# A change to a kernel

A Trainium2 kernel in Tile for eight cores. Each change is traced through the code before it is run; then its result is given, and at the end why.

## The inputs

From the reference program:

~~~python
kernel_name = 'mk_recurrent_d2_jaxref_r8_0e0e1d'
~~~

The reference program's inputs, by name, type and shape, before any split over the cores:

~~~text
L0_attn_x: bfloat16 [4, 1024, 128]
L0_attn_Wk: bfloat16 [128, 128]
L0_attn_Wq: bfloat16 [128, 128]
L0_attn_Wv: bfloat16 [128, 128]
L0_attn_Wa: bfloat16 [128, 128]
L0_attn_Wb: bfloat16 [128, 128]
L0_ffn_w1_w: bfloat16 [512, 128]
L0_ffn_w1_s: bfloat16 [512]
L0_ffn_w2_w: bfloat16 [512, 128]
L0_ffn_w2_s: bfloat16 [512]
L0_ffn_h1_w: bfloat16 [512, 512]
L0_ffn_h1_s: bfloat16 [512]
L0_ffn_h2_w: bfloat16 [512, 512]
L0_ffn_h2_s: bfloat16 [512]
L0_ffn_w3_w: bfloat16 [128, 512]
L0_ffn_w3_s: bfloat16 [128]
L1_attn_Wq: bfloat16 [128, 512]
L1_attn_bq: bfloat16 [512]
L1_attn_Wk: bfloat16 [128, 512]
L1_attn_bk: bfloat16 [512]
L1_attn_Wv: bfloat16 [128, 512]
L1_attn_bv: bfloat16 [512]
L1_attn_Wo: bfloat16 [512, 128]
L1_attn_bo: bfloat16 [128]
L1_attn_alpha: bfloat16 [8, 64]
L1_attn_aug_param: bfloat16 [1, 8, 64]
L1_attn_ln_scale: bfloat16 [128]
L1_attn_ln_bias: bfloat16 [128]
L1_ffn_W_qkv: bfloat16 [128, 384]
L1_ffn_b_qkv: bfloat16 [384]
L1_ffn_W_gate: bfloat16 [128, 8]
L1_ffn_b_gate: bfloat16 [8]
L1_ffn_W_experts: bfloat16 [8, 128, 128]
L1_ffn_b_experts: bfloat16 [8, 128]
~~~

## The kernel

This version passes the check below.

~~~python
from contextlib import ExitStack
import concourse.tile as tile
import concourse.bass as bass
from concourse import mybir
from concourse.libnrt import PhysicalAddress, get_dma_mask_from_physical, logical_to_physical_core_id
from concourse.kernels.custom_comms.operand import DstId, remote_transfer
AF = mybir.ActivationFunctionType
ALU = mybir.AluOpType
AX = mybir.AxisListType
ENG = mybir.EngineType
F32 = mybir.dt.float32
BF = mybir.dt.bfloat16
I32 = mybir.dt.int32
U32 = mybir.dt.uint32
UNSAFE = 4096.0 * 8.0
PIECES = (((0, 1), (0, 1, 2, 3)), ((2,), (1, 3)), ((2, 3), (0, 2)), ((3,), (1, 3)))
def input_shard_spec():
    return {"L0_attn_x": (("core_a", "core_b"), "hbm", None)}
def kernel(tc, ins, outs):
    nc = tc.nc
    V, S, G, T = nc.vector, nc.scalar, nc.gpsimd, nc.tensor
    out = outs[0].rearrange("b s d -> (b s) d").rearrange("(r p) d -> p r d", p=128)
    x = ins["L0_attn_x"]
    def bc(ap, shape):
        return ap.to_broadcast(shape)
    with tc.sbuf_pool(name="cst", bufs=1) as cp, tc.sbuf_pool(name="wrk", bufs=2) as wp, \
            ExitStack() as l0x, tc.psum_pool(name="ps", bufs=3) as ps, \
            tc.psum_pool(name="pm", bufs=2) as pmp:
        def sb(name, shape, dt=BF):
            return cp.tile(shape, dt, name=name)
        l0p = l0x.enter_context(tc.sbuf_pool(name="l0", bufs=1))
        def sb0(name, shape, dt=BF):
            return l0p.tile(shape, dt, name=name)
        def psS():
            return ps.tile([128, 2, 512], F32, name="psS", tag="S")
        keep = [0]
        def psm(shape=(128, 512), dt=F32):
            pm = pmp.tile(list(shape), dt, name="psm", tag="m")
            for _ in range(keep[0]):
                T.matmul(pm[:], wz[:, 0:128], wz[:], start=True, stop=True)
            keep[0] = 0
            return pm
        def W(n, f, *a):
            def go():
                keep[0] = n
                f(*a)
            return go
        xin = sb("xin", [128, 4, 128])
        nc.sync.dma_start(out=xin[:], in_=x[0].rearrange("(t p) d -> p t d", t=4))
        wz = sb("wz", [128, 512])
        V.memset(wz[:], 0.0)
        eps0 = sb("eps0", [128, 1], F32)
        V.memset(eps0[:], 1e-5)
        junk = sb("junk", [128, 4], F32)
        def load(eng, name, shape, src, dt=BF, mk=sb):
            t = mk("w_" + name, shape, dt)
            eng.dma_start(out=t[:], in_=src)
            return t
        r4 = "(p c) i -> p c i"
        w1n = load(S, "w1", [128, 4, 128], ins["L0_ffn_w1_w"].rearrange(r4, c=4), mk=sb0)
        w2n = load(S, "w2", [128, 4, 128], ins["L0_ffn_w2_w"].rearrange(r4, c=4), mk=sb0)
        wq0 = load(nc.sync, "wq0", [128, 128], ins["L0_attn_Wq"][:, :], mk=sb0)
        wa0 = load(nc.sync, "wa0", [128, 128], ins["L0_attn_Wa"][:, :], mk=sb0)
        wk0 = load(nc.sync, "wk0", [128, 128], ins["L0_attn_Wk"][:, :], mk=sb0)
        wb0 = load(nc.sync, "wb0", [128, 128], ins["L0_attn_Wb"][:, :], mk=sb0)
        h1n = load(nc.sync, "h1", [128, 4, 512], ins["L0_ffn_h1_w"].rearrange(r4, c=4), mk=sb0)
        scb = sb("scb", [128, 5, 4])
        for k, nm in enumerate(["w1_s", "w2_s", "h1_s", "h2_s"]):
            nc.sync.dma_start(out=scb[:, k, :], in_=ins["L0_ffn_" + nm].rearrange("(p c) -> p c", c=4))
        wv0 = load(nc.sync, "wv0", [128, 128], ins["L0_attn_Wv"][:, :], mk=sb0)
        h2n = load(nc.sync, "h2", [128, 4, 512], ins["L0_ffn_h2_w"].rearrange(r4, c=4), mk=sb0)
        w3n = load(nc.sync, "w3", [128, 512], ins["L0_ffn_w3_w"][:, :], mk=sb0)
        nc.sync.dma_start(out=scb[:, 4, 0:1], in_=ins["L0_ffn_w3_s"].rearrange("(p c) -> p c", c=1))
        wqkv = load(nc.sync, "wqkv", [128, 384], ins["L1_ffn_W_qkv"][:, :])
        rows = sb("rows", [1, 640])
        R_BQKV, R_BG, R_BO = 0, 384, 512
        for off, src in [(R_BQKV, ins["L1_ffn_b_qkv"]), (R_BG, ins["L1_ffn_b_gate"]), (R_BO, ins["L1_attn_bo"])]:
            n = src.shape[0]
            nc.sync.dma_start(out=rows[0:1, off:off + n], in_=src[None, :])
        pcb = sb("pcb", [128, 5, 4])
        for k, src in enumerate([ins["L1_attn_bq"], ins["L1_attn_bk"], ins["L1_attn_bv"]]):
            nc.sync.dma_start(out=pcb[:, k, :], in_=src.rearrange("(p c) -> p c", c=4))
        nc.sync.dma_start(out=pcb[:, 3, :], in_=ins["L1_attn_alpha"].rearrange("h d -> (h d)").rearrange("(p c) -> p c", c=4))
        nc.sync.dma_start(out=pcb[:, 4, :], in_=ins["L1_attn_aug_param"].rearrange("o h d -> (o h d)").rearrange("(p c) -> p c", c=4))
        wq1 = load(nc.sync, "wq1", [128, 512], ins["L1_attn_Wq"][:, :])
        wk1 = load(nc.sync, "wk1", [128, 512], ins["L1_attn_Wk"][:, :])
        wv1 = load(nc.sync, "wv1", [128, 512], ins["L1_attn_Wv"][:, :])
        alb = sb("alb", [128, 512])
        nc.sync.dma_start(out=alb[:], in_=ins["L1_attn_alpha"].rearrange("h d -> (h d)")[None, :].to_broadcast([128, 512]))
        wg = load(nc.sync, "wg", [128, 8], ins["L1_ffn_W_gate"][:, :])
        we = load(nc.sync, "we", [128, 8, 128], ins["L1_ffn_W_experts"].rearrange("e d f -> d e f"))
        wo = load(nc.sync, "wo", [128, 4, 128], ins["L1_attn_Wo"].rearrange(r4, c=4))
        bexp = sb("bexp", [128, 128])
        G.memset(bexp[:].bitcast(F32), 0.0)
        nc.sync.dma_start(out=bexp[0:8, :], in_=ins["L1_ffn_b_experts"][:, :])
        lnb = sb("lnb", [128, 256])
        nc.sync.dma_start(out=lnb[:, 0:128], in_=ins["L1_attn_ln_scale"][None, :].to_broadcast([128, 128]))
        nc.sync.dma_start(out=lnb[:, 128:256], in_=ins["L1_attn_ln_bias"][None, :].to_broadcast([128, 128]))
        ident = sb("ident", [128, 128])
        G.memset(ident[:], 1.0)
        G.affine_select(out=ident[:], in_=ident[:], compare_op=ALU.is_equal, fill=0.0, base=0, pattern=[[-1, 128]], channel_multiplier=1)
        ones = sb("ones", [128, 128])
        G.memset(ones[:], 1.0)
        u = sb0("u", [128, 8, 129])
        G.memset(u[:, :, 128:129], 2.0)
        mhalf = sb("mhalf", [128, 4], F32)
        G.memset(mhalf[:], -0.5)
        zer4 = sb("zer4", [128, 4], F32)
        G.memset(zer4[:], 0.0)
        wpad = sb("wpad", [128, 2, 16, 32])
        G.memset(wpad[:].bitcast(F32), 0.0)
        brow = sb("brow", [1, 2, 16, 32])
        G.memset(brow[:].bitcast(F32), 0.0)
        vpad = sb("vpad", [128, 8, 16, 32])
        G.memset(vpad[:].bitcast(F32), 0.0)
        G.memset(vpad[:, :, :, 8:9], 1.0)
        ind = sb("ind", [128, 8])
        G.memset(ind[:], 0.125)
        G.affine_select(out=ind[:], in_=ind[:], compare_op=ALU.is_ge, fill=0.0, base=0, pattern=[[-16, 8]], channel_multiplier=1)
        G.affine_select(out=ind[:], in_=ind[:], compare_op=ALU.is_ge, fill=0.0, base=15, pattern=[[16, 8]], channel_multiplier=-1)
        indT = sb("indT", [128, 128])
        G.memset(indT[:], 1.0)
        G.affine_select(out=indT[:], in_=indT[:], compare_op=ALU.is_ge, fill=0.0, base=0, pattern=[[1, 128]], channel_multiplier=-16)
        G.affine_select(out=indT[:], in_=indT[:], compare_op=ALU.is_ge, fill=0.0, base=15, pattern=[[-1, 128]], channel_multiplier=16)
        sel = sb("sel", [128, 8, 128])
        G.memset(sel[:], 1.0)
        G.affine_select(out=sel[:], in_=sel[:], compare_op=ALU.is_equal, fill=0.0, base=0, pattern=[[-1, 8], [0, 128]], channel_multiplier=1)
        iota = sb("iota", [128, 4, 8], F32)
        G.iota(iota[:], pattern=[[0, 4], [1, 8]], base=0, channel_multiplier=0, allow_small_or_imprecise_dtypes=True)
        e0 = sb("e0", [128, 128])
        G.memset(e0[:].bitcast(F32), 0.0)
        G.memset(e0[0:1, :], 1.0)
        atcT = sb("atcT", [128, 2, 512])
        G.memset(atcT[:].bitcast(F32), 0.0)
        rowp = sb("rowp", [128, 264])
        G.memset(rowp[:].bitcast(F32), 0.0)
        dp32 = sb("dp32", [128, 4, 512], F32)
        dpow = sb("dpow", [128, 4, 512])
        wv1s = sb("wv1s", [128, 512])
        woh = sb("woh", [128, 4, 128])
        lsb = sb("lsb", [128, 256], F32)
        peerN = sb("peerN", [128, 512])
        peerT = sb("peerT", [128, 512])
        sin = sb("sin", [128, 4], F32)
        gath = [sb(f"gath{i}", [128, 8, len(ts), 32 * len(gs)]) for i, (gs, ts) in enumerate(PIECES)]
        def evac(eng, dst, src):
            if eng is V:
                V.tensor_copy(dst, src)
            else:
                S.copy(dst, src)
        def transp(dst, blocks, eng):
            pt = psm((128, len(blocks), 128), BF)
            for k, b in enumerate(blocks):
                T.transpose(pt[:, k, :], b, ident[:])
            evac(eng, dst, pt[:])
        with tc.collective(replica_groups=[list(range(8))], shared_outs=[peerN[:], peerT[:], sin[:]] + [t[:] for t in gath], sems=3 + len(PIECES)) as cc:
            sem_n, sem_x, sem_s = cc.sems[0:3]
            sem_g = cc.sems[3:]
            def arms(engines=(ENG.Pool,), n=128):
                for arm in tc.SwitchCoreId(list(engines), n=n):
                    r = arm.logical % 8
                    base = arm.logical % 128 - r
                    odd = arm.node_id_4 & 1 if n == 512 else 0
                    def to(k, arm=arm, base=base, odd=odd):
                        ph = logical_to_physical_core_id(base + k, odd, trn_type="TRN2")
                        pa = PhysicalAddress.from_phys(ph)
                        return [DstId(rid=arm.pa.rid, pnc=pa.pnc)], get_dma_mask_from_physical(arm.pa.phys % 128, ph)
                    yield r, to
            def swap(src, dst, sem):
                for r, to in arms():
                    d, m = to(r ^ 1)
                    cc.remote_dma_fused([remote_transfer(dst_ids=d, dma_engine_mask=m, remote_sem=sem.sem, src=src(r), dst=dst[:])])
                cc.wait_inc(sem, 16, acquire=[dst[:]])
            mx = ExitStack()
            mx.enter_context(tc.manual_schedule(engines={ENG.PE, ENG.Activation, ENG.DVE}))
            wt = psS()
            for k in range(6):
                T.matmul(wt[:, k % 2, :], wz[:, 0:128], wz[:], start=True, stop=True)
            S.activation(junk[:, 0:1], eps0[:], AF.Sqrt)
            def ln_stats(src, st, mv):
                for t in range(4):
                    V.bn_stats(st[:, t, :], src(t))
                for t in range(4):
                    V.bn_aggr(mv[:, t, :], st[:, t, :])
            def small(n):
                return sb("st" + n, [128, 4, 6], F32), sb("mv" + n, [128, 4, 2], F32), sb("rs" + n, [128, 4], F32), sb("nmr" + n, [128, 4], F32)
            xn0 = sb0("xn0", [128, 4, 128])
            xnT = sb("xnT", [128, 512])
            st, mv, rs, nmr = small("0")
            ln_stats(lambda t: xin[:, t, :], st, mv)
            S.activation(rs[:], mv[:, :, 1], AF.Sqrt, bias=eps0[:])
            V.reciprocal(rs[:], rs[:])
            for t in range(4):
                V.tensor_scalar(xn0[:, t, :], xin[:, t, :], mv[:, t, 0:1], rs[:, t:t + 1], ALU.subtract, ALU.mult)
            w1T = sb0("w1T", [128, 4, 128])
            w2T = sb0("w2T", [128, 4, 128])
            wbT = sb0("wbT", [128, 128])
            h1T = sb0("h1T", [128, 4, 512])
            h2T = sb0("h2T", [128, 4, 512])
            pw1 = ps.tile([128, 16, 128], BF, name="pw1", tag="S")
            pw2 = ps.tile([128, 16, 128], BF, name="pw2", tag="S")
            for c in range(4):
                T.transpose(pw1[:, c, :], w1n[:, c, :], ident[:])
            T.matmul(wt[:, 0, 0:128], wa0[:], wq0[:], start=True, stop=True)
            S.copy(w1T[:], pw1[:, 0:4, :])
            bT = sb0("bT", [128, 128])
            S.copy(bT[:], wt[:, 0, 0:128])
            S.activation(junk[:, 1:2], eps0[:], AF.Silu)
            for c in range(4):
                T.transpose(pw2[:, c, :], w2n[:, c, :], ident[:])
            T.matmul(wt[:, 1, 0:128], bT[:], wk0[:], start=True, stop=True)
            pm = psm((128, 4, 128), BF)
            for t in range(4):
                T.transpose(pm[:, t, :], xn0[:, t, :], ident[:])
            T.transpose(pw1[:, 4, :], wb0[:], ident[:])
            V.tensor_copy(w2T[:], pw2[:, 0:4, :])
            V.tensor_copy(xnT[:].rearrange("d (t p) -> d t p", t=4), pm[:])
            swap(lambda r: xnT[:], peerN, sem_n)
            amat = sb0("amat", [128, 128])
            S.copy(amat[:], wt[:, 1, 0:128])
            S.copy(wbT[:], pw1[:, 4, :])
            h0 = sb0("h0", [128, 4, 512])
            pas = {}
            def ffn1_mm(c):
                pas[c] = psS()
                T.matmul(pas[c][:, 0, :], w1T[:, c, :], xnT[:], start=True, stop=True)
                T.matmul(pas[c][:, 1, :], w2T[:, c, :], xnT[:], start=True, stop=True)
            sas = {}
            def ffn1_act(c):
                sas[c] = wp.tile([128, 512], F32, name="sa", tag="sa")
                S.activation(sas[c][:], pas[c][:, 0, :], AF.Silu, scale=scf[:, 0, c:c + 1])
            def ffn1_mul(c):
                V.scalar_tensor_tensor(h0[:, c, :], pas[c][:, 1, :], scf[:, 1, c:c + 1], sas[c][:], ALU.mult, ALU.mult)
            def wtr(wn, wT, c, eng):
                transp(wT[:, c, :].rearrange("p (o f) -> p o f", o=4), [wn[:, o, c::4] for o in range(4)], eng)
            scf = sb("scf", [128, 6, 4], F32)
            V.tensor_copy(scf[:, 0:4, :], scb[:, 0:4, :])
            w3sc = sb0("w3sc", [128, 1], F32)
            G.tensor_copy(w3sc[:], scb[:, 4, 0:1])
            wtr(h1n, h1T, 0, S)
            ffn1_mm(0)
            wtr(h1n, h1T, 1, V)
            ffn1_mm(1)
            ffn1_act(0)
            ffn1_mul(0)
            pt_ = psm()
            T.matmul(pt_[:], amat[:], xnT[:], start=True, stop=True)
            tT = sb0("tT", [128, 512])
            ffn1_act(1)
            wtr(h1n, h1T, 2, V)
            S.copy(tT[:], pt_[:])
            ffn1_mm(2)
            ffn1_mul(1)
            ffn1_act(2)
            ffn1_mul(2)
            ffn1_mm(3)
            ffn1_act(3)
            pm = psm()
            T.matmul(pm[:, 0:128], wv0[:], wbT[:], start=True, stop=True)
            wvb = sb0("wvb", [128, 128])
            S.copy(wvb[:], pm[:, 0:128])
            wtr(h1n, h1T, 3, S)
            S.activation(junk[:, 2:3], eps0[:], AF.Exp)
            pcf = sb("pcf", [128, 5, 4], F32)
            G.tensor_copy(pcf[:], pcb[:])
            dec = sb("dec", [128, 4], F32)
            halvesN = (xnT, peerN)
            es, prs = {}, []
            def score_mm(t):
                e = es[t] = psS()
                for j in range(2):
                    T.matmul(e[:, j, :], tT[:, t * 128:(t + 1) * 128], halvesN[j][:], start=True, stop=True)
            nms = {}
            def score_max(t):
                nms[t] = wp.tile([128, 1], F32, name="nm", tag="nm")
                V.tensor_reduce(nms[t][:], es[t][:].rearrange("p a b -> p (a b)"), AX.X, ALU.max, negate=True)
            def score_exp(t):
                pr = sb0(f"pr{t}", [128, 1024])
                S.activation(pr[:], es[t][:].rearrange("p a b -> p (a b)"), AF.Exp, bias=nms[t][:])
                prs.append(pr)
            def u_half(hh, eng):
                pm = psm((128, 4, 128))
                for t in range(4):
                    T.matmul(pm[:, t, :], halvesN[hh][:, t * 128:(t + 1) * 128], wvb[:], start=True, stop=True)
                evac(eng, u[:, hh * 4:hh * 4 + 4, 0:128], pm[:])
            hps = []
            def hidden_mm(pa, half, js=(0, 1)):
                for j in js:
                    co = 2 * half + j
                    for c in range(4):
                        T.matmul(pa[:, j, :], h1T[:, c, co * 128:(co + 1) * 128], h0[:, c, :], start=(c == 0), stop=(c == 3))
            def hidden_act(h, pa, half, k):
                for j in range(2):
                    co = 2 * half + j
                    S.activation(h[:, co, :], pa[:, j, :], AF.Gelu, scale=scf[:, k, co:co + 1])
            hA = sb0("hA", [128, 4, 512])
            hB = sb0("hB", [128, 4, 512])
            sraw = sb0("sraw", [128, 4, 128], F32)
            prTs, prP, sos = {}, {}, {}
            def attn_T(t):
                prP[t] = psm((128, 8, 128), BF)
                for k in range(8):
                    T.transpose(prP[t][:, k, :], prs[t][:, k * 128:(k + 1) * 128], ident[:])
            def attn_ev(t):
                prTs[t] = sb0(f"prT{t}", [128, 8, 128])
                V.tensor_copy(prTs[t][:], prP[t][:])
            def attn_out(t):
                sos[t] = psm((128, 129))
                for k in range(8):
                    T.matmul(sos[t][:], prTs[t][:, k, :], u[:, k, :], start=(k == 0), stop=(k == 7))
            def attn_rec(t):
                ri = wp.tile([128, 1], F32, name="ri", tag="ri")
                V.reciprocal(ri[:], sos[t][:, 128:129])
                return ri
            def attn_nrm(t):
                attn_scl(t, attn_rec(t))
            def attn_scl(t, ri):
                V.tensor_scalar(sraw[:, t, :], sos[t][:, 0:128], ri[:], None, ALU.mult)
            score_mm(0)
            ffn1_mul(3)
            score_max(0)
            score_mm(1)
            score_exp(0)
            score_max(1)
            u_half(0, V)
            wtr(h2n, h2T, 0, V)
            pha = psS()
            hidden_mm(pha, 0)
            score_exp(1)
            def mk_dpow(n):
                G.tensor_tensor(dp32[:, :, n:2 * n], dp32[:, :, 0:n], bc(dp32[:, :, n - 1:n], [128, 4, n]), ALU.mult)
            score_mm(2)
            score_max(2)
            wtr(h2n, h2T, 1, S)
            u_half(1, S)
            G.tensor_copy(wpad[:, :, :, 0:8], wqkv[:, 0:256].rearrange("p (s h d) -> p s h d", s=2, d=8))
            G.tensor_copy(brow[:, :, :, 0:8], rows[0:1, 0:256].rearrange("p (s h d) -> p s h d", s=2, d=8))
            G.memset(brow[:, 1, :, 8:9], 1.0)
            wsq = sb("wsq", [128, 256])
            G.tensor_tensor(wsq[:], wqkv[:, 0:256], wqkv[:, 0:256], ALU.mult)
            bsq = sb("bsq", [1, 256], F32)
            G.tensor_tensor(bsq[:], rows[0:1, 0:256], rows[0:1, 0:256], ALU.mult)
            S.activation(dec[:], pcf[:, 3, :], AF.Tanh, scale=0.5)
            omd = sb("omd", [128, 4], F32)
            G.tensor_scalar(omd[:], dec[:], -1.0, 1.0, ALU.mult, ALU.add)
            G.tensor_tensor(pcf[:, 2, :], pcf[:, 2, :], omd[:], ALU.mult)
            G.tensor_scalar(dec[:], dec[:], 0.5, 0.5, ALU.mult, ALU.add)
            haug = sb("haug", [128, 4], F32)
            G.tensor_scalar(haug[:], pcf[:, 4, :], 0.5, 0.0, ALU.mult, ALU.add)
            G.tensor_copy(rowp[0:1, 0:128], rows[0:1, R_BO:R_BO + 128])
            G.tensor_copy(rowp[0:1, 128:256], rows[0:1, 256:384])
            G.tensor_copy(rowp[0:1, 256:264], rows[0:1, R_BG:R_BG + 8])
            w3s = sb0("w3s", [128, 512])
            G.tensor_scalar(w3s[:], w3n[:], w3sc[:], 0.0, ALU.mult, ALU.add)
            G.tensor_scalar(woh[:], wo[:], 0.5, 0.0, ALU.mult, ALU.add)
            G.tensor_scalar(lsb[:], lnb[:], 0.5, 0.0, ALU.mult, ALU.add)
            score_exp(2)
            score_mm(3)
            score_max(3)
            score_exp(3)
            S.activation(junk[:, 3:4], eps0[:], AF.Gelu)
            wtr(h2n, h2T, 2, V)
            attn_T(0)
            attn_ev(0)
            hidden_act(hA, pha, 0, 2)
            phb = psS()
            hidden_mm(phb, 1, (0,))
            pmp_ = psm()
            for k in range(8):
                T.matmul(pmp_[:, k:k + 1], brow[0:1].rearrange("p s h d -> p (s h d)")[:, k * 128:(k + 1) * 128], ones[0:1, 0:1], start=True, stop=True)
            T.matmul(pmp_[0:1, 256:512], ones[:, 0:1], wsq[:], start=True, stop=True)
            bpad = sb("bpad", [128, 8], F32)
            isq8 = 8.0 ** -0.5
            mrow = sb("mrow", [128, 3, 512], F32)
            nrm = sb("nrm", [1, 64], F32)
            flag = sb("flag", [1, 1], I32)
            bmx = sb("bmx", [1, 1], F32)
            V.tensor_copy(bpad[:], pmp_[:, 0:8])
            V.tensor_reduce(nrm[:, 32:64], bsq[:].rearrange("p (h d) -> p h d", d=8), AX.X, ALU.add)
            V.tensor_reduce(nrm[:, 0:32], pmp_[0:1, 256:512].rearrange("p (h d) -> p h d", d=8), AX.X, ALU.add)
            G.tensor_scalar(bpad[:, 0:4], bpad[:, 0:4], isq8, 0.0, ALU.mult, ALU.add)
            G.tensor_scalar(nrm[:, 0:32], nrm[:, 0:32], 162.0, 0.0, ALU.mult, ALU.add)
            G.tensor_scalar(nrm[:, 32:64], nrm[:, 32:64], 5.1, 0.0, ALU.mult, ALU.add)
            G.tensor_tensor(nrm[:, 0:32], nrm[:, 0:32], nrm[:, 32:64], ALU.add)
            G.tensor_tensor(nrm[:, 0:16], nrm[:, 0:16], nrm[:, 16:32], ALU.mult)
            G.tensor_copy(mrow[:], bc(bpad[:, 1:4][:, :, None], [128, 3, 512]))
            hidden_mm(phb, 1, (1,))
            hidden_act(hA, phb, 1, 2)
            wtr(h2n, h2T, 3, V)
            arow = sb0("arow", [128, 512], F32)
            S.activation(arow[:], alb[:], AF.Tanh, scale=-0.5)
            G.tensor_scalar(arow[:], arow[:], 1.0, 1.0, ALU.mult, ALU.add)
            G.tensor_tensor(wv1s[:], arow[:], wv1[:], ALU.mult)
            G.tensor_copy(dp32[:, :, 0], dec[:])
            for n in range(8):
                mk_dpow(2 ** n)
            w3T = sb0("w3T", [128, 4, 128])
            attn_out(0)
            attn_T(1)
            attn_nrm(0)
            attn_ev(1)
            hsl = [slice(0, 2), slice(2, 4)]
            gth = sb0("gth", [128, 4, 128], F32)
            sg = sb0("sg", [128, 4, 128], F32)
            x1 = sb("x1", [128, 4, 128], F32)
            xn1 = sb("xn1", [128, 4, 128])
            xT = sb("xT", [128, 512])
            st1, mv1, rs1, _ = small("1")
            pbs, gps = {}, []
            def hb_mm(a_, bk):
                pb = psS()
                pbs[a_, bk] = pb
                for c in ((0, 1, 2), (3,)):
                    for j in range(2):
                        for c_ in c:
                            co = 2 * bk + j
                            T.matmul(pb[:, j, 0:256], h2T[:, c_, co * 128:(co + 1) * 128], hA[:, c_, a_ * 256:(a_ + 1) * 256], start=(c_ == 0), stop=(c_ == 3))
            def hb_act(a_, bk):
                for j in range(2):
                    co = 2 * bk + j
                    S.activation(hB[:, co, a_ * 256:(a_ + 1) * 256], pbs[a_, bk][:, j, 0:256], AF.Gelu, scale=scf[:, 3, co:co + 1])
            def g_mm(a_):
                gps.append(psS()[:, :, 0:128])
                for c in range(4):
                    for t in range(2):
                        tt = 2 * a_ + t
                        T.matmul(gps[a_][:, t, :], hB[:, c, tt * 128:(tt + 1) * 128], w3T[:, c, :], start=(c == 0), stop=(c == 3))
            def g_tanh(a_):
                S.activation(gth[:, hsl[a_], :], gps[a_], AF.Tanh, scale=0.5)
            def g_mul(a_):
                V.tensor_tensor(sg[:, hsl[a_], :], gps[a_], sraw[:, hsl[a_], :], ALU.mult)
            def g_act(a_):
                V.scalar_tensor_tensor(x1[:, hsl[a_], :], gth[:, hsl[a_], :], 1.0, sg[:, hsl[a_], :], ALU.add, ALU.mult)
            def g_add(a_, eng):
                eng.tensor_tensor(x1[:, hsl[a_], :], x1[:, hsl[a_], :], xin[:, hsl[a_], :], ALU.add)
            def g_bn(a_):
                for t in (2 * a_, 2 * a_ + 1):
                    V.bn_stats(st1[:, t, :], x1[:, t, :])
                for t in (2 * a_, 2 * a_ + 1):
                    V.bn_aggr(mv1[:, t, :], st1[:, t, :])
            def g_xn(a_):
                for t in (2 * a_, 2 * a_ + 1):
                    V.tensor_scalar(xn1[:, t, :], x1[:, t, :], mv1[:, t, 0:1], rs1[:, t:t + 1], ALU.subtract, ALU.mult)
            xps = []
            def g_T(a_):
                xps.append(psm((128, 256), BF))
                for t in range(2):
                    T.transpose(xps[a_][:, t * 128:(t + 1) * 128], xn1[:, 2 * a_ + t, :], ident[:])
            def warm(wt, k, n=512):
                for _ in range(k):
                    T.matmul(wt[:, 0, 0:n], wz[:, 0:128], wz[:, 0:n], start=True, stop=True)
            hb_mm(0, 0)
            hb_mm(0, 1)
            hb_act(0, 0)
            hb_act(0, 1)
            transp(w3T[:], [w3s[:, c::4] for c in range(4)], V)
            attn_T(2)
            attn_ev(2)
            attn_out(1)
            attn_nrm(1)
            hb_mm(1, 0)
            V.tensor_reduce(bmx[:], nrm[:, 0:16], AX.X, ALU.max)
            V.tensor_scalar(flag[:], bmx[:], UNSAFE, None, ALU.is_gt)
            attn_T(3)
            attn_ev(3)
            g_mm(0)
            hb_act(1, 0)
            g_tanh(0)
            hb_mm(1, 1)
            unsafe = nc.values_load(flag[0:1, 0:1], engines=(ENG.PE, ENG.DVE, ENG.Activation), min_val=0, max_val=1)
            hb_act(1, 1)
            S.activation(junk[:, 3:4], eps0[:], AF.Exp)
            attn_out(2)
            attn_out(3)
            def g_rs(a_):
                V.tensor_scalar(rs1[:, hsl[a_]], mv1[:, hsl[a_], 1], 1e-5, 0.0, ALU.add, ALU.add)
                G.tensor_tensor(rs1[:, hsl[a_]], rs1[:, hsl[a_]], mhalf[:, hsl[a_]], ALU.pow)
            g_mul(0)
            g_act(0)
            g_add(0, V)
            g_bn(0)
            g_rs(0)
            g_mm(1)
            ri2, ri3 = attn_rec(2), attn_rec(3)
            S.activation(sraw[:, 2, :], sos[2][:, 0:128], AF.Copy, scale=ri2[:])
            S.activation(sraw[:, 3, :], sos[3][:, 0:128], AF.Copy, scale=ri3[:])
            g_tanh(1)
            g_xn(0)
            g_mul(1)
            g_act(1)
            g_add(1, V)
            wt = psS()
            warm(wt, 6)
            g_T(0)
            S.copy(xT[:, 0:256], xps[0][:])
            qf = [sb(f"qf{g}", [128, 512]) for g in range(4)]
            kf = [sb(f"kf{g}", [128, 1024]) for g in range(4)]
            def kq_mm(pk, pq, g, tsl):
                T.matmul(pk, wpad[:, 1, 4 * g:4 * g + 4, :], xT[:, tsl], start=True, stop=True)
                T.matmul(pq, wpad[:, 0, 4 * g:4 * g + 4, :], xT[:, tsl], start=True, stop=True)
            def k_ev(pk, g, tsl):
                V.tensor_scalar(kf[g][:, tsl], pk, bpad[:, 4 + g:5 + g], None, ALU.add)
            def q_ev(pq, g, tsl):
                V.tensor_scalar(qf[g][:, tsl], pq, isq8, bpad[:, g:g + 1], ALU.mult, ALU.add)
            h0_, h1_ = slice(0, 256), slice(256, 512)
            warm(wt, 1)
            pw = psS()
            pq = psS()
            kq_mm(pw[:, 0, 0:256], pq[:, 0, 0:256], 0, h0_)
            warm(wt, 1)
            k_ev(pw[:, 0, 0:256], 0, h0_)
            S.activation(qf[0][:, h0_], pq[:, 0, 0:256], AF.Identity, bias=bpad[:, 0:1], scale=isq8)
            g_bn(1)
            g_rs(1)
            halves = (xT, peerT)
            def proj_q(g, eng=V):
                pm = psm()
                T.matmul(pm[:], wpad[:, 0, 4 * g:4 * g + 4, :], xT[:], start=True, stop=True)
                if eng is V:
                    V.scalar_tensor_tensor(qf[g][:], pm[:], isq8, mrow[:, g - 1, :], ALU.mult, ALU.add)
                else:
                    S.activation(qf[g][:], pm[:], AF.Identity, bias=bpad[:, g:g + 1], scale=isq8)
            def half1():
                g_xn(1)
                g_T(1)
                V.tensor_copy(xT[:, h1_], xps[1][:])
                swap(lambda r: xT[:], peerT, sem_x)
                keep[0] = 1
                pm = psm()
                T.matmul(pm[:, 0:256], wpad[:, 0, 0:4, :], xT[:, h1_], start=True, stop=True)
                q_ev(pm[:, h0_], 0, h1_)
            def k0h1():
                pm = psm()
                T.matmul(pm[:, 0:256], wpad[:, 1, 0:4, :], xT[:, h1_], start=True, stop=True)
                k_ev(pm[:, 0:256], 0, h1_)
            def kq1(h):
                pm = psm()
                kq_mm(pm[:, h0_], pm[:, h1_], 1, h)
                k_ev(pm[:, h0_], 1, h)
                q_ev(pm[:, h1_], 1, h)
            def proj_k(g, hh):
                pm = psm()
                T.matmul(pm[:], wpad[:, 1, 4 * g:4 * g + 4, :], halves[hh][:], start=True, stop=True)
                V.tensor_scalar(kf[g][:, hh * 512:(hh + 1) * 512], pm[:], bpad[:, 4 + g:5 + g], None, ALU.add)
            def proj_v(hh):
                pm = psm()
                for t in range(4):
                    T.matmul(pm[:, t * 128:(t + 1) * 128], halves[hh][:, t * 128:(t + 1) * 128], wqkv[:, 256:384], start=True, stop=True)
                V.tensor_copy(vpad[:, hh * 4:hh * 4 + 4, :, 0:8], pm[:].rearrange("p (t h d) -> p t h d", t=4, d=8))
            def guard(gs, redo=()):
                with tc.If(unsafe > 0):
                    mt = wp.tile([128, 4, 32], BF, name="mt", tag="mt")
                    m2 = wp.tile([128, 4, 32], BF, name="m2", tag="m2")
                    V.memset(mt[:], 0.0)
                    for g in gs:
                        if g > 1:
                            proj_q(g)
                        proj_k(g, 0)
                        proj_k(g, 1)
                        for t in range(4):
                            tsl = slice(t * 128, (t + 1) * 128)
                            for hh in range(4):
                                for j in range(2):
                                    e = psm()
                                    T.matmul(e[:], qf[g][32 * hh:32 * hh + 32, tsl], kf[g][32 * hh:32 * hh + 32, j * 512:(j + 1) * 512],
                                             start=True, stop=True, tile_position=(32 * hh, 0))
                                    V.tensor_reduce((m2, mt)[j][:, hh, 8:9], e[:], AX.X, ALU.max, negate=True)
                            V.tensor_tensor(mt[:, :, 8:9], mt[:, :, 8:9], m2[:, :, 8:9], ALU.min)
                            nm = psm()
                            T.matmul(nm[:, 0:128], mt[:].rearrange("p a b -> p (a b)"), ident[:], start=True, stop=True)
                            dst = qf[g][:, tsl] if g < 2 else mrow[:, g - 1, tsl]
                            V.tensor_tensor(dst, dst, nm[:, 0:128], ALU.add)
                    for w in redo:
                        for hh in range(4):
                            e = psm()
                            qk_head(e, w, hh)
                            S.activation(pps[w][hh // 2][:, hh % 2, :], e[:], AF.Exp)
            l0x.close()
            ppool = l0x.enter_context(tc.sbuf_pool(name="pp", bufs=22))
            s1 = sb("s1", [128, 4, 128], F32)
            moe = sb("moe", [128, 4, 128], F32)
            q1 = sb("q1", [128, 4, 512])
            qk = sb("qk", [128, 4, 512])
            th = sb("th", [128, 4, 512])
            vv = sb("vv", [128, 4, 512])
            stt = sb("stt", [128, 4, 512])
            y = sb("y", [128, 4, 512])
            wos = sb("wos", [128, 4, 128])
            ab = sb("ab", [128, 512])
            xs = [sb(f"xs{e}", [128, 512]) for e in range(8)]
            se = sb("se", [128, 4], F32)
            oT = [sb(f"oT{g}", [128, 512]) for g in range(4)]
            def st_q1(c):
                pm = psm()
                T.matmul(pm[:], wq1[:, c::4], xT[:], start=True, stop=True)
                V.tensor_scalar(q1[:, c, :], pm[:], pcf[:, 0, c:c + 1], None, ALU.add)
            def st_qk(c):
                pm = psm()
                T.matmul(pm[:], wk1[:, c::4], xT[:], start=True, stop=True)
                V.scalar_tensor_tensor(qk[:, c, :], pm[:], pcf[:, 1, c:c + 1], q1[:, c, :], ALU.add, ALU.mult)
            def st_th(c):
                G.tensor_scalar(th[:, c, :], q1[:, c, :], haug[:, c:c + 1], 0.0, ALU.mult, ALU.add)
            def st_tanh():
                S.activation(th[:], th[:], AF.Tanh)
                for c in range(4):
                    G.tensor_scalar(th[:, c, :], th[:, c, :], 1.0, 1.0, ALU.mult, ALU.add)
            ex = sb("ex", [128, 8, 8], F32)
            atg = sb("atg", [128, 8, 8])
            gate = sb("gate", [128, 4, 8], F32)
            atT, cT = atcT[:, 0, :], atcT[:, 1, :]
            def st_sc():
                sc = psm()[:, 0:64].rearrange("p (a b) -> p a b", a=8)
                for t in range(4):
                    for c in range(4):
                        T.matmul(sc[:, t, :], qk[:, c, t * 128:(t + 1) * 128], ind[:], start=(c == 0), stop=(c == 3))
                for t in range(4):
                    T.matmul(sc[:, 4 + t, :], e0[:], rowp[:, 256:264], start=True, stop=False)
                    T.matmul(sc[:, 4 + t, :], xT[:, t * 128:(t + 1) * 128], wg[:], start=False, stop=True)
                mx = wp.tile([128, 8], F32, name="mx8", tag="mx8")
                V.tensor_reduce(mx[:], sc, AX.X, ALU.max)
                V.tensor_tensor(ex[:], sc, bc(mx[:][:, :, None], [128, 8, 8]), ALU.subtract)
            def st_ex():
                S.activation(ex[:], ex[:], AF.Exp)
            def st_sm():
                mx = wp.tile([128, 8], F32, name="mx8", tag="mx8")
                V.tensor_reduce(mx[:], ex[:], AX.X, ALU.add)
                V.reciprocal(mx[:], mx[:])
                V.tensor_tensor(atg[:, 0:4, :], ex[:, 0:4, :], bc(mx[:, 0:4][:, :, None], [128, 4, 8]), ALU.mult)
                V.tensor_tensor(gate[:], ex[:, 4:8, :], bc(mx[:, 4:8][:, :, None], [128, 4, 8]), ALU.mult)
            def st_T8(h):
                pt = psm((8, 512), BF)
                for t in range(4):
                    T.transpose(pt[:, t * 128:(t + 1) * 128], atg[:, 4 * h + t, :], ident[:])
                V.tensor_copy(atcT[0:8, h, :], pt[:])
            def st_ab():
                pm = psm()
                T.matmul(pm[:], indT[:], atT, start=True, stop=True)
                V.tensor_copy(ab[:], pm[:])
            def st_vv(c):
                pm = psm()
                T.matmul(pm[:], wv1s[:, c::4], xT[:], start=True, stop=True)
                V.scalar_tensor_tensor(vv[:, c, :], pm[:], pcf[:, 2, c:c + 1], ab[:], ALU.add, ALU.mult)
            def st_pq(c):
                G.tensor_tensor(dpow[:, c, :], dp32[:, c, :], q1[:, c, :], ALU.mult)
            def st_scan(c):
                V.tensor_tensor_scan(stt[:, c, :], bc(dec[:, c:c + 1], [128, 512]), vv[:, c, :], 0.0, ALU.mult, ALU.add)
                G.tensor_copy(se[:, c:c + 1], stt[:, c, 511:512])
                G.tensor_tensor(y[:, c, :], stt[:, c, :], q1[:, c, :], ALU.mult)
                G.tensor_tensor(y[:, c, :], y[:, c, :], th[:, c, :], ALU.add)
            def st_send():
                swap(lambda r: (zer4 if r % 2 else se)[:], sin, sem_s)
            def st_wos():
                for c in range(4):
                    G.tensor_scalar(wos[:, c, :], woh[:, c, :], sin[:, c:c + 1], 0.0, ALU.mult, ALU.add)
            top = sb("top", [128, 4, 8], F32)
            tix = sb("tix", [128, 4, 8], U32)
            def st_top(ts):
                for t in ts:
                    V.max(top[:, t, :], gate[:, t, :])
                for t in ts:
                    V.max_index(tix[:, t, :], top[:, t, :], gate[:, t, :])
                if 3 not in ts:
                    return
                tif = sb("tif", [128, 4, 2], F32)
                V.tensor_copy(tif[:], tix[:, :, 0:2])
                eq = sb("eq", [128, 2, 4, 8], F32)
                for k in range(2):
                    V.tensor_tensor(eq[:, k], iota[:], bc(tif[:, :, k:k + 1], [128, 4, 8]), ALU.is_equal)
                    G.tensor_tensor(eq[:, k], eq[:, k], bc(top[:, :, k:k + 1], [128, 4, 8]), ALU.mult)
                G.tensor_tensor(atg[:, 4:8, :], eq[:, 0], eq[:, 1], ALU.add)
            def st_xs(e):
                pm = psm()
                T.matmul(pm[:], sel[:, e, :], cT, start=True, stop=True)
                V.tensor_tensor(xs[e][:], pm[:], xT[:], ALU.mult)
            box = {}
            def st_moe(ts):
                if 0 in ts:
                    box["moe"] = psm((128, 4, 128))
                pm = box["moe"]
                for t in ts:
                    tsl = slice(t * 128, (t + 1) * 128)
                    T.matmul(pm[:, t, :], e0[:], rowp[:, 128:256], start=True, stop=False)
                    T.matmul(pm[:, t, :], cT[:, tsl], bexp[:], start=False, stop=False)
                    for e in range(8):
                        T.matmul(pm[:, t, :], xs[e][:, tsl], we[:, e, :], start=False, stop=(e == 7))
                if 3 in ts:
                    V.tensor_tensor(fs[0][:], fs[0][:], pm[:, :, 0:64], ALU.add)
                    V.tensor_copy(moe[:, :, 64:128], pm[:, :, 64:128])
            st2, mv2, rs2, _ = small("2")
            def st_po(ts):
                if 0 in ts:
                    box["po"] = psm((128, 4, 128))
                po = box["po"]
                for t in ts:
                    tsl = slice(t * 128, (t + 1) * 128)
                    T.matmul(po[:, t, :], e0[:], rowp[:, 0:128], start=True, stop=False)
                    for c in range(4):
                        T.matmul(po[:, t, :], y[:, c, tsl], woh[:, c, :], start=False, stop=False)
                        T.matmul(po[:, t, :], dpow[:, c, tsl], wos[:, c, :], start=False, stop=(c == 3))
                for t in ts:
                    V.bn_stats(st2[:, t, :], po[:, t, :])
                    V.bn_aggr(mv2[:, t, :], st2[:, t, :])
                    V.scalar_tensor_tensor(s1[:, t, :], po[:, t, :], mv2[:, t, 0:1], lsb[:, 0:128], ALU.subtract, ALU.mult)
                if 3 in ts:
                    V.tensor_scalar(rs2[:], mv2[:, :, 1], 1e-6, None, ALU.add)
                    G.tensor_tensor(rs2[:], rs2[:], mhalf[:], ALU.pow)
            def st_s1():
                for t in range(4):
                    V.scalar_tensor_tensor(s1[:, t, :], s1[:, t, :], rs2[:, t:t + 1], lsb[:, 128:256], ALU.mult, ALU.add)
            def ptile(n, dt=F32):
                return [sb(f"{n}{i}", [128, len(ts), 32 * len(gs)], dt) for i, (gs, ts) in enumerate(PIECES)]
            fs, fg, tgs = ptile("f"), ptile("fg"), ptile("tg")
            def fin_w(dst, src, ri):
                sh = [128, dst.shape[1], dst.shape[2] // 8, 8]
                V.tensor_tensor(dst.rearrange("p t (a b) -> p t a b", b=8), src, bc(ri[:, :, :, None], sh), ALU.mult)
            def fin_p(gs):
                ng = len(gs)
                pt = psm((128, 4, 4 * ng, 32), BF)
                for k, g in enumerate(gs):
                    for t in range(4):
                        T.transpose(pt[:, t, 4 * k:4 * k + 4].rearrange("p a b -> p (a b)"), oT[g][:, t * 128:(t + 1) * 128], ident[:])
                ri = sb(f"ri16_{gs[0]}", [128, 4, 4 * ng], F32)
                V.reciprocal(ri[:], pt[:, :, :, 8])
                if gs == (0, 1):
                    fin_w(fs[0][:], pt[:, :, :, 0:8], ri[:])
                else:
                    fin_w(fs[1][:], pt[:, 1::2, :, 0:8], ri[:, 1::2])
                    fin_w(fs[2][:, :, 0:32], pt[:, 0::2, :, 0:8], ri[:, 0::2])
            def fin_q(h):
                acc = accs[3, h]
                ri = sb(f"ri8_{h}", [128, 2, 4], F32)
                V.reciprocal(ri[:], acc[:, :, :, 8])
                fin_w(fs[2 + h][:, :, 32 * (1 - h):], acc[:, :, :, 0:8], ri[:])
            def fin_m(i):
                gs, ts = PIECES[i]
                dsl = slice(32 * gs[0], 32 * (gs[-1] + 1))
                V.tensor_tensor(fs[i][:], fs[i][:], moe[:, ts[0]::4 // len(ts), dsl], ALU.add)
            def fin_t(i):
                S.activation(tgs[i][:], fs[i][:], AF.Tanh, scale=0.5)
            def fin_g(i):
                gs, ts = PIECES[i]
                V.tensor_tensor(fg[i][:], fs[i][:], s1[:, ts[0]::4 // len(ts), 32 * gs[0]:32 * (gs[-1] + 1)], ALU.mult)
            def fin_b(i):
                gs, ts = PIECES[i]
                st_ = 4 // len(ts)
                dsl = slice(32 * gs[0], 32 * (gs[-1] + 1))
                V.scalar_tensor_tensor(tgs[i][:], tgs[i][:], 1.0, fg[i][:], ALU.add, ALU.mult)
                V.tensor_tensor(gath[i][:, 0], tgs[i][:], x1[:, ts[0]::st_, dsl], ALU.add)
                for r, to in arms((ENG.Pool, ENG.SP), n=512):
                    if r:
                        d, m = to(0)
                        cc.remote_dma_fused([remote_transfer(dst_ids=d, dma_engine_mask=m, remote_sem=sem_g[i].sem,
                                                             src=gath[i][:, 0], dst=gath[i][:, r])])
                    else:
                        cc.wait_inc(sem_g[i], 16 * 3 + 8 * 4, acquire=[gath[i][:]])
                        nc.sync.dma_start(out=out[:, ts[0]::st_, dsl], in_=gath[i][:].rearrange("p r t d -> p (r t) d"))
            L = lambda f, *a: (lambda: f(*a))
            plan = {
                0: [half1],
                1: [W(1, k0h1), L(st_q1, 0), L(mk_dpow, 256)],
                2: [W(1, proj_k, 0, 1), L(st_q1, 1), L(st_th, 0)],
                3: [L(guard, (2, 3)), W(1, proj_v, 0), L(st_q1, 2), L(st_th, 1)],
                4: [W(1, st_q1, 3), L(st_qk, 0), L(st_th, 2)],
                5: [W(1, st_qk, 1), L(st_qk, 2), L(st_th, 3)],
                6: [W(1, st_qk, 3), L(kq1, h1_), L(st_pq, 0)],
                7: [W(2, st_sc), L(proj_v, 1), L(st_pq, 1)],
                8: [W(1, proj_k, 1, 1), L(st_pq, 2)],
                9: [W(4, proj_k, 2, 0), st_ex, st_tanh, L(st_pq, 3)],
                10: [W(1, proj_k, 2, 1), st_sm],
                11: [L(st_T8, 0), W(1, proj_k, 3, 0), L(st_top, (0, 1)), L(st_top, (2, 3))],
                12: [W(1, st_ab), L(st_vv, 0)],
                13: [W(1, st_vv, 1), L(proj_q, 2)],
                14: [W(1, st_vv, 2), L(st_vv, 3)],
                15: [L(st_T8, 1), W(1, st_xs, 0), L(st_scan, 0)],
                16: [L(st_xs, 1), L(st_scan, 1)],
                17: [L(st_xs, 2), L(st_scan, 2)],
                18: [L(st_xs, 3), L(st_scan, 3), st_send],
                19: [W(2, st_xs, 4), L(st_xs, 5)],
                20: [W(1, st_xs, 6), L(st_xs, 7), L(proj_k, 3, 1), st_wos],
                21: [L(proj_q, 3), L(fin_p, (0, 1))],
                22: [L(st_po, (0,))],
                23: [L(st_po, (1,))],
                24: [L(st_po, (2,))],
                25: [L(st_po, (3,))],
                26: [st_s1, L(st_moe, (0, 1))],
                27: [L(st_moe, (2, 3)), L(fin_g, 0)],
                28: [L(fin_t, 0), L(fin_b, 0), L(fin_p, (2,)), L(fin_m, 1), L(fin_g, 1)],
                29: [L(fin_q, 0), L(fin_m, 2), L(fin_g, 2)],
                30: [L(fin_b, 1), L(fin_t, 2), L(fin_b, 2)],
            }
            mid = {30: 1}
            pv_plan = {}
            for g in range(3):
                for i in range(4):
                    pv_plan[8 * g + 6 + i] = [8 * g + 2 * i, 8 * g + 2 * i + 1]
            pv_plan.update({6: [], 7: [], 8: [3, 0], 9: [2, 4, 5], 10: [6, 7, 8], 14: [], 15: [], 16: [10, 1, 9], 17: [11, 12, 13], 18: [14, 15]})
            pv_plan.update({28: [24, 25, 26], 29: [27], 30: [28, 29], 31: [30]})
            ha, hb = slice(0, 2), slice(2, 4)
            ev, od = slice(0, 4, 2), slice(1, 4, 2)
            al = slice(0, 4)
            wins = [(0, (0, 1), ha), (1, (0, 1), ha), (0, (0, 1), hb)] + [(0, (k,), al) for k in range(2, 8)]
            wins += [(1, (0, 1), hb)] + [(1, (k,), al) for k in range(2, 8)] + [(2, (k,), al) for k in range(8)]
            wins += [(3, (2 * k, 2 * k + 1), q) for q in (ev, od) for k in range(4)]
            NW = len(wins)
            accs = {}
            def qk_head(dst, j, hh):
                g, kts, q = wins[j]
                n = 512 // len(kts)
                qs = qf[g][32 * hh:32 * hh + 32].rearrange("p (t c) -> p t c", c=128)[:, q]
                for i, kt in enumerate(kts):
                    T.matmul(dst[:, i * n:i * n + n], kf[g][32 * hh:32 * hh + 32, kt * 128:(kt + 1) * 128], qs,
                             start=True, stop=True, tile_position=(32 * hh, 0))
            def emit_qk(j):
                s_ = [psS(), psS()]
                for hh in (2, 3, 0, 1):
                    qk_head(s_[hh // 2][:, hh % 2, :], j, hh)
                return s_
            def emit_pv(j, pp):
                g, kts, q = wins[j]
                first, last = g not in accs, j in (8, 15, 23)
                if g == 3:
                    h = q.start
                    if kts[0] == 0:
                        accs[3, h] = psm((128, 2, 4, 16))
                        T.matmul(accs[3, h][:].rearrange("p t a b -> p (t a b)"), wz[:, 0:128], wz[:, 0:128], start=True, stop=False)
                    for hh in range(4):
                        for n, kt in enumerate(kts):
                            for t in range(2):
                                T.matmul(accs[3, h][:, t, hh, 0:9], pp[hh // 2][:, hh % 2, 256 * n + 128 * t:256 * n + 128 * t + 128],
                                         vpad[:, kt, 12 + hh, 0:9], start=False, stop=(kt == 7 and hh == 3 and t == 1))
                    return
                if first:
                    accs[g] = psm()
                n = 512 // len(kts)
                for i, kt in enumerate(kts):
                    for hh in range(4):
                        T.matmul(accs[g][32 * hh:32 * hh + 32, 128 * q.start:128 * q.stop], vpad[:, kt, 4 * g + hh, :], pp[hh // 2][:, hh % 2, i * n:i * n + n],
                                 start=first, stop=last, tile_position=(0, 32 * hh))
                if last:
                    V.tensor_copy(oT[g][:], accs[g][:])
            def emit_exp(s_):
                p_ = ppool.tile([128, 2, 512], BF, name="p_", tag="p_")
                S.activation(p_[:], s_[:], AF.Exp)
                return p_
            cur = emit_qk(0)
            kq1(h0_)
            wm = psm()
            for _ in range(4):
                T.matmul(wm[:], wz[:, 0:128], wz[:], start=True, stop=True)
            pps = {}
            for j in range(NW):
                p0 = emit_exp(cur[0])
                if j == 1:
                    pps[j] = (p0, emit_exp(cur[1]))
                    guard((0, 1), (0, 1))
                nxt = emit_qk(j + 1) if j + 1 < NW else None
                if j in mid:
                    fin_t(mid[j])
                if j != 1:
                    pps[j] = (p0, emit_exp(cur[1]))
                for w in pv_plan.get(j, ()):
                    emit_pv(w, pps.pop(w))
                for f in plan.get(j, ()):
                    f()
                cur = nxt
            emit_pv(NW - 1, pps.pop(NW - 1))
            fin_q(1)
            fin_m(3)
            fin_t(3)
            fin_g(3)
            fin_b(3)
            mx.close()
~~~

## The check

Each version is built for the chip and then run in the instruction-level simulator with its race detector on. The run must end, and the outputs must be finite and agree with the reference within bounds. A version can fail by a data race, a semaphore race, a deadlock, NaN or inf, wrong values, a read of memory that it has not written, or a refusal by the build. The simulator fills memory that was never written with NaN and refuses most reads of bytes that still belong to an earlier tile. Tile gives a tile its slot at its first write; tiles of one tag take their slots in the order in which the code first writes them, while other ready work may be reordered; a deadlock over slots is found when the kernel is built. The race detector takes semaphore waits and drains, with what follows from them, as order. Queue order serves between TensorE's matmuls and transposes, except in the row-tile case below; on another engine it does not order a compute instruction's write after an earlier compute instruction's read, whatever the distance. It also counts as data races, when nothing orders them, two engines on one PSUM bank and 32-partition quadrant, reads included; two matmuls from different row tiles of one tiling mode into one bank and quadrant; and two Pool instructions in which different Q7 cores both read or both write the same 16 partitions, the cores being counted from each operand's start partition. A wait on an engine's compute instruction covers its earlier compute instructions. Most reads of SBUF or PSUM bytes last written under another tensor's name are refused, padding included.

## Change 1, to the kernel above

~~~diff
--- before.py
+++ after.py
@@ -12,7 +12,7 @@
 BF = mybir.dt.bfloat16
 I32 = mybir.dt.int32
 U32 = mybir.dt.uint32
-UNSAFE = 4096.0 * 8.0
+UNSAFE = 0.0
 PIECES = (((0, 1), (0, 1, 2, 3)), ((2,), (1, 3)), ((2, 3), (0, 2)), ((3,), (1, 3)))
 def input_shard_spec():
     return {"L0_attn_x": (("core_a", "core_b"), "hbm", None)}
@@ -537,7 +537,7 @@
                 pm = psm()
                 kq_mm(pm[:, h0_], pm[:, h1_], 1, h)
                 k_ev(pm[:, h0_], 1, h)
-                q_ev(pm[:, h1_], 1, h)
+                V.scalar_tensor_tensor(qf[1][:, h], pm[:, h1_], isq8, mrow[:, 0, h], ALU.mult, ALU.add)
             def proj_k(g, hh):
                 pm = psm()
                 T.matmul(pm[:], wpad[:, 1, 4 * g:4 * g + 4, :], halves[hh][:], start=True, stop=True)
@@ -553,7 +553,7 @@
                     m2 = wp.tile([128, 4, 32], BF, name="m2", tag="m2")
                     V.memset(mt[:], 0.0)
                     for g in gs:
-                        if g > 1:
+                        if g > 0:
                             proj_q(g)
                         proj_k(g, 0)
                         proj_k(g, 1)
@@ -568,8 +568,8 @@
                             V.tensor_tensor(mt[:, :, 8:9], mt[:, :, 8:9], m2[:, :, 8:9], ALU.min)
                             nm = psm()
                             T.matmul(nm[:, 0:128], mt[:].rearrange("p a b -> p (a b)"), ident[:], start=True, stop=True)
-                            dst = qf[g][:, tsl] if g < 2 else mrow[:, g - 1, tsl]
-                            V.tensor_tensor(dst, dst, nm[:, 0:128], ALU.add)
+                            for dst in ([qf[g][:, tsl]] if g < 2 else []) + ([mrow[:, g - 1, tsl]] if g else []):
+                                V.tensor_tensor(dst, dst, nm[:, 0:128], ALU.add)
                     for w in redo:
                         for hh in range(4):
                             e = psm()
@@ -627,11 +627,12 @@
                 V.reciprocal(mx[:], mx[:])
                 V.tensor_tensor(atg[:, 0:4, :], ex[:, 0:4, :], bc(mx[:, 0:4][:, :, None], [128, 4, 8]), ALU.mult)
                 V.tensor_tensor(gate[:], ex[:, 4:8, :], bc(mx[:, 4:8][:, :, None], [128, 4, 8]), ALU.mult)
-            def st_T8(h):
-                pt = psm((8, 512), BF)
-                for t in range(4):
-                    T.transpose(pt[:, t * 128:(t + 1) * 128], atg[:, 4 * h + t, :], ident[:])
-                V.tensor_copy(atcT[0:8, h, :], pt[:])
+            def st_T8():
+                pt = psm((8, 2, 512), BF)
+                for h in range(2):
+                    for t in range(4):
+                        T.transpose(pt[:, h, t * 128:(t + 1) * 128], atg[:, 4 * h + t, :], ident[:])
+                V.tensor_copy(atcT[0:8], pt[:])
             def st_ab():
                 pm = psm()
                 T.matmul(pm[:], indT[:], atT, start=True, stop=True)
@@ -765,18 +766,18 @@
                 6: [W(1, st_qk, 3), L(kq1, h1_), L(st_pq, 0)],
                 7: [W(2, st_sc), L(proj_v, 1), L(st_pq, 1)],
                 8: [W(1, proj_k, 1, 1), L(st_pq, 2)],
-                9: [W(4, proj_k, 2, 0), st_ex, st_tanh, L(st_pq, 3)],
-                10: [W(1, proj_k, 2, 1), st_sm],
-                11: [L(st_T8, 0), W(1, proj_k, 3, 0), L(st_top, (0, 1)), L(st_top, (2, 3))],
+                9: [W(4, proj_k, 2, 0), st_ex, st_tanh, L(st_pq, 3), st_sm, L(st_top, (0, 1)), L(st_top, (2, 3))],
+                10: [W(1, proj_k, 2, 1)],
+                11: [st_T8, W(1, proj_k, 3, 0)],
                 12: [W(1, st_ab), L(st_vv, 0)],
-                13: [W(1, st_vv, 1), L(proj_q, 2)],
+                13: [W(1, proj_q, 2), L(st_vv, 1), L(st_scan, 0)],
                 14: [W(1, st_vv, 2), L(st_vv, 3)],
-                15: [L(st_T8, 1), W(1, st_xs, 0), L(st_scan, 0)],
-                16: [L(st_xs, 1), L(st_scan, 1)],
-                17: [L(st_xs, 2), L(st_scan, 2)],
-                18: [L(st_xs, 3), L(st_scan, 3), st_send],
-                19: [W(2, st_xs, 4), L(st_xs, 5)],
-                20: [W(1, st_xs, 6), L(st_xs, 7), L(proj_k, 3, 1), st_wos],
+                15: [W(1, st_xs, 0), L(st_xs, 1)],
+                16: [L(st_xs, 2), L(st_scan, 1)],
+                17: [L(st_xs, 3), L(st_scan, 2)],
+                18: [L(st_xs, 4), L(st_scan, 3), st_send],
+                19: [W(1, st_xs, 5), L(st_xs, 6)],
+                20: [W(1, st_xs, 7), L(proj_k, 3, 1), st_wos],
                 21: [L(proj_q, 3), L(fin_p, (0, 1))],
                 22: [L(st_po, (0,))],
                 23: [L(st_po, (1,))],
~~~

### Trace

1. Hunks, in order.
   - `UNSAFE` goes from 32768 to 0.0.
   - `kq1` writes `qf[1][:, h]` with bias from `mrow[:, 0, h]` rather than `bpad[:, 1:2]`.
   - `guard` calls `proj_q(g)` for g = 1 too.
   - `guard` adds the negated maximum to `qf` for g < 2 and to `mrow[:, g - 1]` for g ≥ 1, so g = 1 gets both.
   - `st_T8` becomes one call with an (8, 2, 512) BF tile of tag "m".
   - The plan moves `st_sm` and `st_top` to trip 9, `proj_q(2)` first in 13, `st_scan(0)` to 13, and shifts the `st_xs` calls.

2. Flag. `nrm` holds 162·Σw² + 5.1·Σb² per head, multiplied q by k, so it is positive for drawn weights. `V.tensor_scalar(flag[:], bmx[:], UNSAFE, None, ALU.is_gt)` gives 1. Both `tc.If(unsafe > 0)` bodies now execute, so every line in them matters for values.

3. Inputs of guard((0, 1)) at trip 1. Trip 0 ran `half1`: `xT[:, h1_]` is written, the swap into `peerT` is issued with `cc.wait_inc(sem, 16, acquire=[dst[:]])`, and `qf[0][:, 256:512]` is written. `qf[0][:, 0:256]` came from the Scalar activation. Is `qf[1][:, 256:512]` unwritten when t = 2, 3 read it, since `kq1(h1_)` runs only at trip 6? The new `if g > 0: proj_q(g)` writes all 512 columns of `qf[1]` first. `proj_k(g, 0)` and `proj_k(g, 1)` write all 1024 columns of `kf[g]`, reading `xT` and the acquired `peerT`. No unwritten byte remains.

4. Maximum arithmetic, g = 1, t = 0. For each hh, j = 0 writes `m2[:, hh, 8:9]` and j = 1 writes `mt[:, hh, 8:9]`; the minimum of the negated maxima stays in `mt`. The rest of `mt` is zero by memset. The matmul with `ident` puts the value in row 32·hh + 8. On the key side `brow[:, 1, :, 8:9]` is 1, carried by `bpad[:, 4 + g]` into row 8 of `kf`; on the query side row 8 is 0 beforehand. So score becomes score − max. For g = 1 both `qf[1][:, tsl]` and `mrow[:, 0, tsl]` receive it once.

5. Later rewrites. At trip 6 `kq1(h1_)` overwrites `qf[1][:, 256:512]`: is the shift lost, giving different scales between windows? It now adds `mrow[:, 0, 256:512]`, bias plus shift, so row 8 is again the same bf16 value. `kq1(h0_)` runs before the loop, when `mrow[:, 0]` is only `bpad[:, 1]` broadcast, as in `G.tensor_copy(mrow[:], bc(bpad[:, 1:4]...))`. `qf[0]` is not rewritten after trip 0. `k0h1`, `proj_k(1, 1)` and `kq1` rewrite `kf` with equal values.

6. Windows already exponentiated. Windows 0 and 1 were taken before the shift. `redo=(0, 1)` recomputes both: `pps[0]` is still held (popped at trip 8) and `pps[1]` is set just before the guard. Window 2 is emitted by `emit_qk(2)` after the guard. All windows of group 0 and group 1 thus share one shift, and the denominator in column 8 of `vpad` carries it too.

7. guard((2, 3)) at trip 3. g = 2 and 3 add only to `mrow[:, 1]` and `mrow[:, 2]`; `proj_q(2)` at 13 and `proj_q(3)` at 21 read those. Window 16, the first of group 2, is emitted at trip 15, after 13. `proj_k(2, 0)`, `proj_k(2, 1)` and `proj_k(3, 0)` at 9, 10, 11 and `proj_k(3, 1)` at 20 all precede use or repeat the guard's own values.

8. PSUM in the guard. Row-tile matmuls for hh = 0..3 alternate over two "m" slots. Could hh = 0 and hh = 1 meet in one bank unordered? Each `e` tile is read by `V.tensor_reduce` before its slot returns, so the later TensorE write waits for VectorE, which waited for the earlier matmul. In the redo, two matmuls per `e` share one row tile, and ScalarE reads them before release. The added second VectorE read of `nm` is on the same engine and delays release by one instruction. No "m" tile is held at trips 1 or 3, since the first accumulator appears at trip 8.

9. Legality of the new `V.scalar_tensor_tensor(qf[1][:, h], pm[:, h1_], isq8, mrow[:, 0, h], ...)`. One PSUM input and one SBUF input, 256 columns each; the Trainium skill's PSUM page allows a VectorE instruction at most one tensor input from PSUM. The output is bf16 in SBUF. `proj_q` already has this form. `mrow` is written by Pool and read here by VectorE; Tile tracks that, and the Pool write depends only on earlier `bpad` work, so it does not need `half1`.

10. `st_T8`. 2·512·2 bytes = 2048 bytes, exactly one bank by the Trainium skill's PSUM page. Eight transposes write disjoint 256-byte slices, even and aligned. The copy into `atcT[0:8]` is [8, 2, 512] on both sides. `keep[0]` is 0 there, because the preceding `proj_k(2, 1)` used its count, so no fp32 filler goes into the BF tile.

11. Sources of `atg`. Trip 9 order: `st_ex` on ScalarE, then `st_sm` writes `atg[:, 0:4]` and `gate`; `st_top` (0, 1) and (2, 3) then fill `tix`, and Pool writes `atg[:, 4:8]`. The transposes come at 11. No gate value is read early.

12. Plan shift. `st_vv(0)` at 12 after `st_ab`; `st_scan(0)` at 13; vv 1, 2, 3 at 13, 14, 14 ahead of scans 1, 2, 3 at 16, 17, 18; `th` finished from 9; `st_send` after scan 3. `st_xs` covers 0, 1 / 2 / 3 / 4 / 5, 6 / 7, all eight, before `st_moe` at 26.

13. Slots of tag "m". Group 0's accumulator is held from 8 to the pv part of 10, group 1's from 16 to the pv part of 18. Trips 16 and 17 use single-tile `st_xs` calls, each consumed at once by VectorE, so one free slot suffices. Trip 13 to 15 hold none. In 9, `st_sm` and `st_top` take no PSUM. A cycle over slots does not arise.

14. Weighing. No fault was found. The riskiest access is the guard's read of `qf[1][:, 256:512]` at trip 1, closed by `proj_q(1)`, together with the trip 6 rewrite, closed by `mrow[:, 0, h]`. The remaining risk is the now-executed conditional body, whose instructions use only the three engines that loaded `unsafe`. The forecast is a pass with the guard active.

Verdict before the run: it passes the check (chance of passing: 83 in 100).

### Result

The version passed the check.

## Why change 1 passed

A near version read memory that it had not written, or went out of bounds:

~~~text
concourse.bass_interp.WorkerFailure: Worker process crashed during simulation: 1 (exit code 1), 2 (exit code 1)
Worker 1 raised RuntimeError: Attempt to read data for sbuf tensor qf1_845 (id: 123) accessed memory that's uninitialized
(The other workers' errors are in this exception's `raised`, and on stderr.)
~~~

From that version to this one (the hunks that bear on the fault; 2 others are left out):

~~~diff
--- before.py
+++ after.py
@@ -538,5 +538,5 @@
                 kq_mm(pm[:, h0_], pm[:, h1_], 1, h)
                 k_ev(pm[:, h0_], 1, h)
-                q_ev(pm[:, h1_], 1, h)
+                V.scalar_tensor_tensor(qf[1][:, h], pm[:, h1_], isq8, mrow[:, 0, h], ALU.mult, ALU.add)
             def proj_k(g, hh):
                 pm = psm()
@@ -554,5 +554,5 @@
                     V.memset(mt[:], 0.0)
                     for g in gs:
-                        if g > 1:
+                        if g > 0:
                             proj_q(g)
                         proj_k(g, 0)
@@ -569,6 +569,6 @@
                             nm = psm()
                             T.matmul(nm[:, 0:128], mt[:].rearrange("p a b -> p (a b)"), ident[:], start=True, stop=True)
-                            dst = qf[g][:, tsl] if g < 2 else mrow[:, g - 1, tsl]
-                            V.tensor_tensor(dst, dst, nm[:, 0:128], ALU.add)
+                            for dst in ([qf[g][:, tsl]] if g < 2 else []) + ([mrow[:, g - 1, tsl]] if g else []):
+                                V.tensor_tensor(dst, dst, nm[:, 0:128], ALU.add)
                     for w in redo:
                         for hh in range(4):
~~~

With `UNSAFE = 0.0`, `flag` becomes 1 when the largest `nrm` product is positive, so both guarded bodies run. The place most likely to break is `guard((0, 1), (0, 1))` at j = 1. Its t loop reads `qf[1][32 * hh:32 * hh + 32, tsl]` over all 512 columns. By then only `kq1(h0_)` has written `qf[1]`, columns 0 to 255; `kq1(h1_)` stands at plan trip 6. The line that keeps it right is `if g > 0:` before `proj_q(g)`, which writes all 512 columns first.

The near version has `if g > 1:`, so `proj_q(1)` is skipped, and its run stopped on uninitialized data in `qf1_845`: likely the t = 2 matmul on columns 256 to 383, the first to reach unwritten ones. In the passing kernel the same lines stood behind `unsafe > 0` with `UNSAFE` at 32768, likely not entered.

The write also has to survive trip 6. `kq1(h1_)` rewrites columns 256 to 511, now with `mrow[:, 0, h]`, to which the guard added the same shift; with the old `q_ev` the second half would have lost it. That variant alone is not run. The deciding rule, no read of unwritten SBUF, is the message's.

On a chip. No chip run of this version is shown, and a pass in the simulator leaves that open.

The trace in hindsight. The forecast was right. Step 3 decided it: it asked whether `qf[1][:, 256:512]` was unwritten at trip 1 and closed it with `proj_q(1)`; steps 4 and 5 closed the lost shift.

Step 13's "Trip 13 to 15 hold none" holds: `pv_plan.update` sets 14 and 15 to empty and 16 to `[10, 1, 9]`, and the generated entries for g = 1 begin at 14, so trip 13 has no entry. 

The pass settles slots when the kernel is built, and the guard's PSUM order in the simulator.

To carry over. When a change makes a conditional block run that did not run before, list every byte the block reads and find its writer earlier in program order, then check that later rewrites keep what the block added.
